# A change to a kernel

A Trainium2 kernel in raw Bass. Each change is traced through the code before it is run; then its result is given, and at the end why.

## The inputs

The reference program's inputs, by name, type and shape:

~~~text
L0_attn_hidden_states: float32 [2, 512, 512]
L0_attn_qkv_w: float32 [512, 1536]
L0_attn_qkv_b: float32 [1536]
L0_attn_out_w: float32 [512, 512]
L0_attn_out_b: float32 [512]
L0_ffn_W_gate: float32 [1376, 512]
L0_ffn_W_up: float32 [1376, 512]
L0_ffn_W_down: float32 [512, 1376]
L1_attn_Win: float32 [64, 512]
L1_attn_bin: float32 [64]
L1_attn_ln1_w: float32 [4, 64]
L1_attn_ln1_b: float32 [4, 64]
L1_attn_phz_re: float32 [4, 64]
L1_attn_phz_im: float32 [4, 64]
L1_attn_lc_re: float32 [4, 64]
L1_attn_lc_im: float32 [4, 64]
L1_attn_sc_lin: float32 [4, 64]
L1_attn_ln2_w: float32 [4, 64]
L1_attn_ln2_b: float32 [4, 64]
L1_attn_W1: float32 [4, 256, 64]
L1_attn_b1: float32 [4, 256]
L1_attn_W2: float32 [4, 64, 256]
L1_attn_b2: float32 [4, 64]
L1_attn_lnl_w: float32 [64]
L1_attn_lnl_b: float32 [64]
L1_attn_Wout: float32 [512, 64]
L1_attn_bout: float32 [512]
L1_ffn_w_gate: float32 [8, 170, 64]
L1_ffn_w_up: float32 [8, 170, 64]
L1_ffn_w_down: float32 [8, 64, 170]
~~~

## The kernel

This version passes the check below. Parts that the changes do not touch are left out, as marked.

~~~python
import numpy as np
import concourse.bass as bass
from concourse import mybir
f32 = mybir.dt.float32
f32r = mybir.dt.float32r
bf16 = mybir.dt.bfloat16
ALU = mybir.AluOpType
ACT = mybir.ActivationFunctionType
AX = mybir.AxisListType
P = 128
B, S, E, H = 2, 512, 512, 32
D = E // H
NT = S // P
KC = E // P
FC = 11
GROUPS = 8
ROWS = 48
HEAD_ROWS = ROWS + 2
PAIRS = 16
EPS = 1e-5
MASK_L, MASK_R = 652.0, -408.0
DEPTH, C1, F1 = 4, 64, 256
OCT, H8 = 8, 170
HID1 = OCT * H8
def oct_signs():
    s = np.zeros((8, 8, 8), np.float32)
    s[0, 0, 0] = 1.0
    for i in range(1, 8):
        s[0, i, i] = s[i, 0, i] = 1.0
        s[i, i, 0] = -1.0
    for a, b, c in [(1, 2, 3), (1, 4, 5), (1, 7, 6), (2, 4, 6), (2, 5, 7), (3, 4, 7), (3, 6, 5)]:
        for x, y, z in ((a, b, c), (b, c, a), (c, a, b)):
            s[x, y, z], s[y, x, z] = 1.0, -1.0
    return np.array([[s[i ^ k, i, k] for k in range(8)] for i in range(8)], np.float32)
A_TILES = [[(0, 3, 0)], [(0, 2, 0), (0, 0, 384)], [(0, 1, 0), (1, 1, 256)], [(1, 3, 0)], [(1, 2, 0), (1, 0, 384)]]
B_TILES = [[(0, 0, 0)], [(0, 1, 0), (0, 3, 384)], [(0, 2, 0), (1, 2, 256)], [(1, 0, 0)], [(1, 1, 0), (1, 3, 384)]]
PARTS = 5
TASKS = PARTS * GROUPS
LAG = 5
SCORE_SLOTS = TASKS + LAG
SLOTS = SCORE_SLOTS + FC + 1
U_DOWN, U_OUT = 34, 45
UNITS = U_OUT + KC
Q_UNIT, K_UNIT, V_UNIT = (0, 8, 12, 18), (1, 9, 13, 19), 2
FFN_UNIT = [6, 7, 10, 11, 14, 15, 16, 17] + list(range(20, 34))
IN_FRONT = 3 * KC
FILL = 6
TRIPLES = (U_DOWN - FILL) * KC
JOBS = U_DOWN - KC
QK_OF = {**{u: (0, c) for c, u in enumerate(Q_UNIT)}, **{u: (1, c) for c, u in enumerate(K_UNIT)}}
FFN_OF = {u: w for w, u in enumerate(FFN_UNIT)}
COPIED = [u for u in sorted(QK_OF) if u >= FILL]
def job(u):
    return u if u < V_UNIT else u - KC
LAST_DOWN = SCORE_SLOTS + FC
NORM_STATS, NORM_ROWS, NORM_TURN = SCORE_SLOTS + 3, SCORE_SLOTS + 5, SCORE_SLOTS + 7
def block_at(i, kt):
    return next((x, c) for x, blocks in enumerate(B_TILES) for i0, kt0, c in blocks if (i0, kt0) == (i, kt))
def triple_slot(k):
    return max(-1, (k - IN_FRONT) * SCORE_SLOTS // (TRIPLES - IN_FRONT))
def triples_in(s):
    return [k for k in range(TRIPLES) if triple_slot(k) == s]
def units_after(s):
    return [FILL + k // KC for k in triples_in(s - 1) if k % KC == KC - 1]
def unit_slot(u):
    return triple_slot(KC * (u - FILL) + KC - 1) if u >= FILL else -1
def raw_in_slot(s):
    return [u for u in range(RAW_HEAD, U_DOWN + RAW) if max(0, unit_slot(min(u - 9, U_DOWN - 1)) + 1) == s]
def split_in_slot(s):
    return [u for u in range(FILL, U_DOWN + SPLIT) if (unit_slot(u - SPLIT) + 1 + (u >= U_DOWN) if u - SPLIT >= FILL else 0) == s]
def rest_in_slot(s):
    return [u for u in sorted(QK_OF) if u >= FILL and unit_slot(u) + 4 == s]
def written_in(s):
    return [u for u in sorted(QK_OF) if u >= FILL and unit_slot(u) + 5 == s]
def read_in(s):
    return next((g for g in range(1, GROUPS) if (1 if g == 1 else max(PARTS * g - 5, unit_slot(K_UNIT[g // 2]) + 7)) == s), None)
def down_in(s):
    f = s - (SCORE_SLOTS + 1)
    return f if 0 <= f < FC else None
def parted_in(s):
    early = {SCORE_SLOTS - 5: 0, SCORE_SLOTS - 3: 1}
    f = down_in(s + 2)
    return early.get(s, f if f is not None and f >= 2 else None)
def context_in(s):
    return {LAST_DOWN - 1: (0, 1), LAST_DOWN: (2, 3)}.get(s, ())
def score_in(s):
    return divmod(s, PARTS) if s < TASKS else None
def prob_in(s):
    return divmod(s - LAG, PARTS) if 0 <= s - LAG < TASKS else None
def max_in(s):
    g, x = divmod(s, PARTS)
    j = {3: 2 * g, 0: 2 * g - 1}.get(x, -1)
    return j if 0 <= j < PAIRS else None
def pv_in(s):
    g, kt = divmod(s - 11, PARTS)
    return (g, kt) if s >= 11 and g < GROUPS and kt <= NT else None
def ctx_in(s):
    return (s - 16) // PARTS if s >= 16 and (s - 16) % PARTS == 0 and (s - 16) // PARTS < GROUPS else None
def turns_in(s):
    return {NORM_TURN: (0, 1), NORM_TURN + 1: (2, 3)}.get(s, ())
def turn_order():
    at = {}
    for s in range(SLOTS):
        if ctx_in(s) is not None:
            at["ctx", ctx_in(s)] = len(at)
        if max_in(s) is not None:
            at["max", max_in(s)] = len(at)
        for kc in turns_in(s):
            at["xn", kc] = len(at)
        for kc in context_in(s):
            at["ctxf", kc] = len(at)
    return at
TURN = turn_order()
TURNS = len(TURN)
def turn_banks():
    banks = list(range(KC))
    for b in range(B):
        banks += [x % 2 if kind in ("xn", "ctxf") else 0 for kind, x in TURN]
    banks += [2 * (kc % 2) for kc in range(KC)]
    return [(k, banks[:n].count(k)) for n, k in enumerate(banks)]
TURN_BANK = turn_banks()
HI_BY_ACT = FILL + 3
RAW_HEAD = 12
RAW, SPLIT = 4, 5
WARM = 10
COPIES = (50, 49)
def copies_in(b, s):
    at = [9 + 36 * n // COPIES[b] for n in range(COPIES[b])]
    return at.count(s)
X_OUT, X_BACK = (24, 25, 26, 27), (32, 33, 34, 35)
W_GATE, W_UP, W_DOWN = range(3)
FLAT = OCT * H8 * C1 // P
HCOLS = FC * P
SIGN = oct_signs()
PRE, ENTRY = 4, [("norm", 5), ("prep", 2), ("rows", 3), ("turn", 0, 1), ("turn", 1, 1), ("turn", 2, 1), ("turn", 3, 2), ("proj", 2)]
LAYER = [("var", 0, 3), ("spread", 0, 2), ("scan", 0, 4), ("unturn", 0, 3), ("conv", 0, 2),
         ("var", 1, 3), ("spread", 1, 1), ("mlp", 1, 0, 1), ("mlp", 1, 1, 1), ("mlpout", 1, 2)]
MORE = {("unturn", 2), ("unturn", 4), ("var", 5)}
LAST = [("var", 2 * DEPTH, 3), ("spread", 2 * DEPTH, 2), ("last", 0, 2), ("last", 1, 2), ("last", 2, 2), ("last", 3, 0)]
def items1():
    out = []
    for b in range(B):
        out += [("hid", b, f, m, half) for f in range(FC) for m in range(2) for half in range(2)]
        out += [("down", b, pr, f) for pr in range(2) for f in range(FC)]
    return out
def steps1():
    items = items1()
    seq, n = [], 0
    def take(k):
        nonlocal n
        for _ in range(k):
            if n < len(items):
                seq.append(("item", n, items[n]))
                n += 1
    take(PRE)
    for *step, k in ENTRY:
        seq.append(tuple(step))
        take(k)
    for l in range(DEPTH):
        for name, half, *rest in LAYER:
            seq.append((name, 2 * l + half, *rest[:-1]))
            take(rest[-1] + ((name, 2 * l + half) in MORE))
    for *step, k in LAST:
        seq.append(tuple(step))
        take(k)
    take(len(items))
    return seq
STEPS1 = steps1()
DOWN_HI = [unit_slot(U_DOWN - SPLIT + n) + 1 if n < SPLIT else min(SCORE_SLOTS - 3 + n, LAST_DOWN) for n in range(FC + KC)]
AHEAD, HS = 4, 4
TD_PART = 6
def down_number(b, pr, f):
    return FC * (2 * b + pr) + f
LAST_ROWS = down_number(B - 1, 1, FC - HS)
HALVES = (slice(0, E // 2), slice(E // 2, E))
def program(nc, A, out):
    at = [0]
    def sb(name, shape, dt, offset=None):
        size = int(np.prod(shape[1:])) * (2 if dt == bf16 else 4)
        if offset is None:
            offset = at[0]
            at[0] += (size + 31) // 32 * 32
        return nc.alloc_sbuf_tensor_at(name, shape, dt, offset=BASE + offset)
    BASE = (nc.sbuf_base + 31) // 32 * 32
# ... lines 185 to 187 left out
    seq_mean = sb("seq_mean", [P, B], f32)
    o_bias = at[0]
    rope_cos = sb("rope_cos", [P, S], f32)
    rope_sin = sb("rope_sin", [P, S], f32)
# ... lines 192 to 209 left out
    X = sb("X", [P, NT, E], f32)
# ... lines 211 to 227 left out
    V = sb("V", [P, NT, H * 32], f32)
# ... lines 229 to 233 left out
    probs_T = [[sb(f"probs_T{n}{x}", [P, 2, 512], f32, offset=o_pt0 + 4096 * x if n == 0 and x < 3 else o_pt + 4096 * (PARTS * n + x - 3))
                for x in range(PARTS)] for n in range(2)]
# ... lines 236 to 300 left out
    NORM = [(X, xn_first, XN1[0]), (x_next, xn_later[0], XN1[0]), (x_next, xn_later[1], XN1[0]), (X, xn_last, XN1[1])]
    def bank(name):
        return nc.alloc_psum_tensor(name, [P, 512], f32)[:, :]
    score_ps = nc.alloc_psum_tensor("score_ps", [P, 2, 512], f32)
    scoreT_ps = nc.alloc_psum_tensor("scoreT_ps", [P, 2, 512], f32)
    one_turn_ps = bank("one_turn_ps")
    ctx_ps = bank("ctx_ps")
# ... lines 308 to 311 left out
    V_BANKS = [scoreT_ps[:, 0, :], scoreT_ps[:, 1, :], ctx_ps, one_turn_ps]
    out_ps = [proj_ps[1], ctx_ps, proj_ps[0], one_turn_ps]
    OUT_TILES = (3, 0, 1, 2)
# ... lines 315 to 318 left out
    LAST_BANKS = [[entry_ps, spread_ps], [small_ps, chain_ps]]
    mlp_silu = [re_state, im_state, re_rows, im_rows]
    def sem(name):
        return nc.alloc_semaphore(name)
# ... lines 323 to 434 left out
    x2_d = nc.dram_tensor("x2_scratch", (B, NT, P, E), f32, kind="Internal").ap()
    tern_d = [nc.dram_tensor(f"tern{w}", (2, P * FLAT), f32, kind="Internal").ap() for w in range(3)]
    rows_d = [[nc.dram_tensor(f"rows{t}{b}", (KC, 8, HEAD_ROWS, S), f32, kind="Internal").ap() for t in range(2)] for b in range(B)]
    arr_d = [nc.dram_tensor(f"arranged{w}", shape, f32, kind="Internal").ap() for w, shape in
             enumerate(((E, HCOLS), (E, HCOLS), (HCOLS, E)))]
    def block_of(w, i, k, rows, width):
        return (0 if SIGN[i, k] > 0 else P * FLAT) + (i ^ k) * rows * width
# ... lines 442 to 458 left out
    ARRANGE = arrangement()
    def wide(ap, n):
        return ap.unsqueeze(1).broadcast_to([P, n, ap.shape[-1]])
    def F32(t):
        return t.bitcast(f32)
    def unit_free(n):
        b, u = divmod(n, UNITS)
        if V_UNIT <= u < FILL:
            return (v_used, (KC - 1) * b + u - V_UNIT + 1) if u < FILL - 1 else (v_done, NT * (b + 1))
        if u < U_DOWN:
            return proj_done, JOBS * b + job(u) + 1
        if u < U_OUT:
            return down_used, FC * b + u - U_DOWN + 1
        return out_used, KC * b + u - U_OUT + 1
    def rope_job(b, u):
        return 8 * b + 2 * QK_OF[u][1] + QK_OF[u][0]
    def written(b, t, c, x):
        return rows_d[b][t][c][:, 2 + D * x:2 + D * x + D, :].rearrange("h d s -> d h s")
    def hi_by_act(n):
        u = n % UNITS
        return u < HI_BY_ACT or u >= U_DOWN
    def copied(b, key):
        return turn_released(use(b, key))
    def turn_released(n):
        k, before = TURN_BANK[n]
        return turn_free[k], before + 1
    def turn_bank(n):
        return turn_ps[TURN_BANK[n][0]]
    def turn_done(n):
        return turn_free[TURN_BANK[n][0]]
    def job_bank(u):
        return first_ps[job(u)] if job(u) < 2 else proj_ps[job(u) % 2]
    def norm_use(k, kc):
        return kc if k == 0 else use(k - 1, ("xn", kc)) if k <= B else KC + TURNS * B + kc
    def use(b, key):
        return KC + TURNS * b + TURN[key]
    def released(b, u):
        return job_released(b, job(u))
    def job_released(b, n):
        copied_jobs = [job(u) for u in COPIED]
        if n in copied_jobs:
            return rope_copied, len(COPIED) * b + copied_jobs.index(n) + 1
        return proj_free, (JOBS - len(COPIED)) * b + sum(k not in copied_jobs for k in range(n + 1))
    with nc.Block() as block:
        @block.sync
        def _(sp):
# ... lines 505 to 509 left out
            def load(b, u):
                n = b * UNITS + u
                if n >= 2 * UNITS:
                    return
                if n >= RAW:
                    sp.wait_ge(unit_ready, n - RAW + 1)
                sp.dma_start(raw[n % RAW][:, :], w_dram[n % UNITS]).then_inc(raw_in[n % RAW], 16)
            def write_rows(b, u):
                t, c = QK_OF[u]
                r = rope_job(b, u)
                sp.wait_ge(rows_hi_ready, r + 1)
                for x in ((0, 2), (0, 1))[t]:
                    sp.dma_start(written(b, t, c, x), F32(rows_hi[t][:, :])).then_inc(rows_stored, 16)
                sp.wait_ge(rows_lo_ready, r + 1)
                sp.dma_start(written(b, t, c, (1, 2)[t]), F32(rows_lo[t][:, :])).then_inc(rows_stored, 16)
            def read_rows(b, g):
                n = GROUPS * b + g
                c, h = g // 2, 4 * (g % 2)
                sp.wait_ge(rows_stored, 96 * (KC * b + c + 1))
                if g == 0:
                    sp.wait_ge(edges_in, 32 * (b + 1))
                if n >= 3:
                    sp.wait_ge(scoreT_done, PARTS * (n - 2))
                for t, stack in enumerate((q_st, k_st)):
                    for hh in range(2):
                        sp.dma_start(F32(stack[n % 3][64 * hh:64 * hh + HEAD_ROWS, :, :]),
                                     rows_d[b][t][c][h + hh:h + 4:2].rearrange("p r s -> r p s")).then_inc(stack_in[n % 3], 16)
            def write_edges(b):
                for t in range(2):
                    sp.dma_start(rows_d[b][t][:, :, 0:2, :], A["edges"][t]).then_inc(edges_in, 16)
# ... lines 540 to 587 left out
            assert not copies
            sp.wait_ge(arranged, 16 * len(ARRANGE))
            sp.wait_ge(turned_ready, 8 * B)
            sp.wait_ge(pv_done, GROUPS * B)
            for dst, src in ((w1T[:, :, :], A["w1T"]), (w2T[:, :, :, :], A["w2T"]), (woT[:, :], A["woT"]), (bout[:, :], A["bout"].partition_broadcast(P))):
                sp.dma_start(dst, src).then_inc(small1_in, 16)
# ... lines 594 to 609 left out
        def _(pool):
            nc.gpsimd.memset(half[:, :], -0.5).then_inc(ones_set, 1)
            nc.gpsimd.memset(V[:, :, :], 1.0).then_inc(ones_set, 1)
            def split(n):
                if not hi_by_act(n):
                    pool.wait_ge(raw_in[n % RAW], 16 * (n // RAW + 1))
                    if n >= SPLIT:
                        pool.wait_ge(*unit_free(n - SPLIT))
                    nc.gpsimd.tensor_scalar(w_hi[n % SPLIT][:, :], raw[n % RAW][:, :], 1.0, 0.0, ALU.mult, ALU.add).then_inc(hi_done, 1)
                pool.wait_ge(hi_done, n + 1)
                nc.gpsimd.tensor_tensor(w_lo[n % SPLIT][:, :], raw[n % RAW][:, :], F32(w_hi[n % SPLIT][:, :]),
                                        ALU.subtract).then_inc(unit_ready, 1)
            def rope_lo(b, u):
                t, r = QK_OF[u][0], rope_job(b, u)
                pool.wait_ge(rows_hi_ready, r + 1)
                if r >= 2:
                    pool.wait_ge(rows_stored, 96 * (r // 2))
                nc.gpsimd.tensor_tensor(rows_lo[t][:, :], turned_rows[t][:, :], F32(rows_hi[t][:, :]), ALU.subtract).then_inc(rows_lo_ready, 1)
            def join_maxima(b, j):
                pool.wait_ge(part_ready, TASKS * b + PARTS * (j // 2) + (3, 5)[j % 2])
                if PAIRS * b + j == 0:
                    pool.wait_ge(cols_set, 1)
                if PAIRS * b + j >= 2:
                    b0, j0 = divmod(PAIRS * b + j - 2, PAIRS)
                    pool.wait_ge(turned, use(b0, ("max", j0)) + 1)
                maxima = row_max[:, j % 2, :].rearrange("p (t h) -> p t h", t=NT)
                hi, lo = (max_cols[:, j % 2, :, x:34:32] for x in range(2))
                nc.gpsimd.tensor_scalar(hi, maxima, 1.0, 0.0, ALU.mult, ALU.add).then_inc(max_hi, 1)
                pool.wait_ge(max_hi, PAIRS * b + j + 1)
                nc.gpsimd.tensor_tensor(lo, maxima, F32(hi), ALU.subtract).then_inc(max_ready, 1)
            def keep_causal(b, s):
                g, x = prob_in(s)
                pool.wait_ge(probs_ready, TASKS * b + s - LAG + 1)
                for _, _, c in B_TILES[x]:
                    block = probs_T[g % 2][x][:, :, c:c + P]
                    m = nc.gpsimd.affine_select(out=block, in_=block, pattern=[[0, 2], [1, P]], compare_op=ALU.is_ge, fill=0.0,
                                                base=0, channel_multiplier=-1)
                m.then_inc(probs_masked, 1)
# ... lines 648 to 652 left out
                def step(ins):
                    steps[0] += 1
                    ins.then_inc(ph_step, 1)
                    pool.wait_ge(ph_step, steps[0])
# ... lines 657 to 674 left out
            def norm_rstd(k):
                pool.wait_ge(mv_ready, NT * (k + 1))
                nc.gpsimd.tensor_scalar(var_eps0[:, :], mean_var[:, :, 1], EPS, 1.0, ALU.add, ALU.mult).then_inc(eps_added, 1)
                pool.wait_ge(eps_added, k + 2)
                nc.gpsimd.tensor_tensor(rstd[:, :], var_eps0[:, :], half[:, 0:NT], ALU.pow).then_inc(rstd_ready, 1)
# ... lines 680 to 715 left out
            def table_start(l):
                if l == 2:
                    pool.wait_ge(centred, 1)
                if l >= 3:
                    pool.wait_ge(conv_done, l - 2)
                nc.gpsimd.tensor_scalar(rotation[l % 3][:, :, 0], polar_v[:, 4:6, l], 1.0, 0.0, mult, add).then_inc(tab_step, 1)
            def table_double(l, e):
                m, T = 1 << e, rotation[l % 3]
                base = l * (1 + 4 * 9) + 1 + 4 * e
                pool.wait_ge(tab_step, base)
                nc.gpsimd.tensor_scalar(tab_a[:, :, 0:m], T[:, :, 0:m], T[:, 0, m - 1:m], 1.0, mult, mult).then_inc(tab_step, 1)
                nc.gpsimd.tensor_scalar(tab_b[:, :, 0:m], T[:, :, 0:m], T[:, 1, m - 1:m], 1.0, mult, mult).then_inc(tab_step, 1)
                pool.wait_ge(tab_step, base + 2)
                nc.gpsimd.tensor_tensor(T[:, 0, m:2 * m], tab_a[:, 0, 0:m], tab_b[:, 1, 0:m], sub).then_inc(tab_step, 1)
                nc.gpsimd.tensor_tensor(T[:, 1, m:2 * m], tab_b[:, 0, 0:m], tab_a[:, 1, 0:m], add).then_inc(tab_step, 1)
# ... lines 731 to 749 left out
            for step in STEPS1:
                if step[0] != "item":
                    chain = step[0]
                if step[0] == "item":
                    _, n, it = step
                    nxt = items1()[n + AHEAD] if n + AHEAD < len(items1()) else None
                    if nxt and nxt[0] == "down":
                        _, b, pr, f = nxt
                        d = down_number(b, pr, f)
                        pool.wait_ge(hs1_hi, d + 1)
                        nc.gpsimd.tensor_tensor(hsL[d % HS][:, :], hidden1_T[:, f, 256 * pr:256 * pr + 256], F32(hsH[d % HS][:, :]),
                                                sub).then_inc(hs1_ready, 1)
                    if todo and nxt and nxt[0] == "hid" and chain not in ("proj", "conv", "mlpout", "var"):
                        l, e = todo.pop(0)
                        table_start(l) if e < 0 else table_double(l, e)
# ... lines 765 to 768 left out
                elif step in (("spread", 0), ("conv", 2)):
                    l = 2 if step[0] == "spread" else 3
                    todo += [(l, -1)] + [(l, e) for e in range(9)]
        @block.tensor
        def _(pe):
            def turn(b, key, blocks):
                n = use(b, key)
                if TURN_BANK[n][1]:
                    pe.wait_ge(turn_done(n), TURN_BANK[n][1])
                for c, src in enumerate(blocks):
                    m = nc.tensor.transpose(turn_bank(n)[:, c * P:(c + 1) * P], src, ident[:, :])
                m.then_inc(turned, 1)
            def passes(acc, lh, ll, rh, rl, first, last):
                nc.tensor.matmul(acc, lh, rh, start=first, stop=False)
                nc.tensor.matmul(acc, ll, rh, start=False, stop=False)
                return nc.tensor.matmul(acc, lh, rl, start=False, stop=last)
            def unit(b, u):
                n = UNITS * b + u
                return w_hi[n % SPLIT], w_lo[n % SPLIT]
            def max_turn(b, j):
                pe.wait_ge(max_ready, PAIRS * b + j + 1)
                if PAIRS * b + j == 0:
                    pe.wait_ge(ident_rounded, 1)
                n = use(b, ("max", j))
                if TURN_BANK[n][1]:
                    pe.wait_ge(turn_done(n), TURN_BANK[n][1])
                for qt in range(NT):
                    m = nc.tensor.matmul(turn_bank(n)[0:34, qt * P:(qt + 1) * P], max_cols[:, j % 2, qt, :], ident_r[:, :], start=True, stop=True)
                m.then_inc(turned, 1)
            def stacks(b, j, hh):
                n = (GROUPS * b + j // 2) % 3
                rows = slice(64 * hh, 64 * hh + HEAD_ROWS)
                return q_st[n][rows, j % 2, :], k_st[n][rows, j % 2, :]
            def scores(b, g, x):
                for part, (i, qt, c) in enumerate(A_TILES[x]):
                    for hh in range(2):
                        q, k = stacks(b, 2 * g + i, hh)
                        m = nc.tensor.matmul(score_ps[:, hh, c:c + (qt + 1) * P], q[:, qt * P:(qt + 1) * P], k[:, 0:(qt + 1) * P],
                                             start=part == 0, stop=True, skip_group_check=part > 0)
                m.then_inc(score_done, 1)
            def scores_T(b, g, x):
                for part, (i, kt, c) in enumerate(B_TILES[x]):
                    for hh in range(2):
                        q, k = stacks(b, 2 * g + i, hh)
                        m = nc.tensor.matmul(scoreT_ps[:, hh, c:c + S - kt * P], k[:, kt * P:(kt + 1) * P], q[:, kt * P:],
                                             start=part == 0, stop=True, skip_group_check=part > 0)
                m.then_inc(scoreT_done, 1)
            def norm_turn(k, chunks=range(KC)):
                pe.wait_ge(xn_ready, NT * (k + 1))
                for kc in chunks:
                    n = norm_use(k, kc)
                    if TURN_BANK[n][1]:
                        pe.wait_ge(turn_done(n), TURN_BANK[n][1])
                    for t in range(NT):
                        m = nc.tensor.transpose(turn_bank(n)[:, t * P:(t + 1) * P], NORM[k][1][:, t, kc * P:(kc + 1) * P], ident[:, :])
                    m.then_inc(turned, 1)
            def job_part(b, u, kc):
                if kc == 0:
                    pe.wait_ge(unit_ready, UNITS * b + u + 1)
                    if job(u) >= 2:
                        pe.wait_ge(*job_released(b, job(u) - 2))
                    elif b:
                        pe.wait_ge(gate4_ready, NT * (b - 1) + job(u) + 1)
                wh, wl = unit(b, u)
                c = slice(kc * P, (kc + 1) * P)
                m = passes(job_bank(u), wh[:, c], wl[:, c], xn_hi[:, kc, :], xn_lo[:, kc, :], kc == 0, kc == KC - 1)
                if kc == KC - 1:
                    m.then_inc(proj_done, 1)
            def fill(b, s):
                for k in triples_in(s):
                    job_part(b, FILL + k // KC, k % KC)
            pe.wait_ge(ones_set, 2)
            for n in range(WARM):
                nc.tensor.matmul(proj_ps[1][:, 0:P], V[:, 0, 0:P], V[:, 0, 0:P], start=True, stop=True)
            pe.wait_ge(ident_in, 16)
            for t in range(NT):
                pe.wait_ge(xn_ready, t + 1)
                for kc in range(KC):
                    m = nc.tensor.transpose(turn_bank(norm_use(0, kc))[:, t * P:(t + 1) * P], xn_first[:, t, kc * P:(kc + 1) * P], ident[:, :])
                    if t == NT - 1:
                        m.then_inc(turned, 1)
            for b in range(B):
                for u in (Q_UNIT[0], K_UNIT[0]):
                    for kc in range(KC):
                        if u == 0:
                            n0 = norm_use(b, kc)
                            pe.wait_ge(*turn_released(n0))
# ... lines 856 to 858 left out
                for kc in range(KC):
                    if b == 0 and kc == 1:
                        pe.wait_ge(ones_set, 2)
                        pe.wait_ge(asum_ready, 3)
                        nc.tensor.matmul(proj_ps[1][:, 0:3], V[:, 0, 0:P], abs_sums[:, :], start=True, stop=True).then_inc(tot_ready, 1)
                    pe.wait_ge(unit_ready, UNITS * b + V_UNIT + kc + 1)
                    wh, wl = unit(b, V_UNIT + kc)
# ... lines 866 to 875 left out
                for s in range(SLOTS):
                    if score_in(s):
                        g, x = score_in(s)
                        if s == 0:
                            pe.wait_ge(v_written, NT * (b + 1))
                            pe.wait_ge(*job_released(b, 1))
                        if x == 0:
                            n = GROUPS * b + g
                            pe.wait_ge(stack_in[n % 3], 64 * (n // 3 + 1))
                        if s:
                            pe.wait_ge(part_ready, TASKS * b + s)
                        scores(b, g, x)
                    if prob_in(s):
                        g, x = prob_in(s)
                        if x in (0, 2):
                            pe.wait_ge(*copied(b, ("max", 2 * g + x // 2)))
                        if s > LAG:
                            pe.wait_ge(probs_ready, TASKS * b + s - LAG)
                        scores_T(b, g, x)
                    fill(b, s)
                    if max_in(s) is not None:
                        max_turn(b, max_in(s))
                    if context_in(s):
                        for kc in context_in(s):
                            turn(b, ("ctxf", kc), [ctx_rows[:, t, kc * P:(kc + 1) * P] for t in range(NT)])
                    if down_in(s) is not None:
                        f = down_in(s)
                        pe.wait_ge(hs_ready, FC * b + f + 1)
                        pe.wait_ge(unit_ready, UNITS * b + U_DOWN + f + 1)
                        if f == 0:
                            pe.wait_ge(probs_ready, TASKS * (b + 1))
                        wh, wl = unit(b, U_DOWN + f)
                        for t in range(NT):
                            c = slice(t * P, (t + 1) * P)
                            m = passes(down_ps[t], hsh[f % 2][:, c], hsl[f % 2][:, c], wh[:, :], wl[:, :], f == 0, f == FC - 1)
                        m.then_inc(down_used, 1)
                    if ctx_in(s) is not None:
                        g = ctx_in(s)
                        pe.wait_ge(ctx_copied, GROUPS * b + g + 1)
                        turn(b, ("ctx", g), [ctx_sums[:, t * P:(t + 1) * P] for t in range(NT)])
                    if pv_in(s) and pv_in(s)[1] < NT:
                        g, kt = pv_in(s)
                        if kt == 0:
                            pe.wait_ge(probs_masked, TASKS * b + PARTS * (g + 1))
                            pe.wait_ge(v_written, NT * (b + 1))
                            if GROUPS * b + g:
                                pe.wait_ge(ctx_copied, GROUPS * b + g)
                        for h in range(4):
                            x, c = block_at(h // 2, kt)
                            m = nc.tensor.matmul(ctx_ps[32 * h:32 * h + 32, kt * P:S], V[:, kt, (4 * g + h) * 32:(4 * g + h + 1) * 32],
                                                 probs_T[g % 2][x][:, h % 2, c:c + S - kt * P], start=kt == 0, stop=kt == NT - 1,
                                                 skip_group_check=True)
                        if kt == NT - 1:
                            m.then_inc(pv_done, 1)
                    if turns_in(s):
                        pe.wait_ge(*job_released(b, JOBS - 1))
                        norm_turn(b + 1, turns_in(s))
                for kc in range(KC):
                    pe.wait_ge(*copied(b, ("ctxf", kc)))
                    pe.wait_ge(unit_ready, UNITS * b + U_OUT + kc + 1)
                    wh, wl = unit(b, U_OUT + kc)
                    for x, i in enumerate(OUT_TILES):
                        if kc == 0 and x == 2:
                            pe.wait_ge(*copied(b, ("ctxf", KC - 2)))
                            pe.wait_ge(*copied(b, ("ctxf", KC - 1)))
                        c = slice(i * P, (i + 1) * P)
                        m = passes(out_ps[x], ctx_hi[:, kc, c], ctx_lo[:, kc, c], wh[:, :], wl[:, :], kc == 0, kc == KC - 1)
                        if x == NT - 1:
# ... lines 944 to 946 left out
            def hidden_item(n, b, f, mm, halfway):
# ... lines 948 to 966 left out
                for kc in range(2 * halfway, 2 * halfway + 2):
                    lhs = T[:, kc, f * P:(f + 1) * P]
                    nc.tensor.matmul(hid1_ps[u % 4], lhs, xh[:, kc, :], start=kc == 0, stop=False)
                    m = nc.tensor.matmul(hid1_ps[u % 4], lhs, xl[:, kc, :], start=False, stop=kc == KC - 1)
                if halfway:
                    m.then_inc(hid1_done, 1)
            def down_product(b, pr, f, t):
                d, c = down_number(b, pr, f), slice(t * P, (t + 1) * P)
                nc.tensor.matmul(down1_ps[(pr + b) % 2][t], hsH[d % HS][:, c], down_w1[:, f, :], start=f == 0, stop=False)
                return nc.tensor.matmul(down1_ps[(pr + b) % 2][t], hsL[d % HS][:, c], down_w1[:, f, :], start=False, stop=f == FC - 1)
            def down_item(b, pr, f):
                d = down_number(b, pr, f)
# ... lines 979 to 994 left out
            for step in STEPS1:
# ... lines 996 to 1007 left out
                elif kind == "prep":
                    pe.wait_ge(summed, DEPTH + 1)
                    m = nc.tensor.matmul(small_ps[:, 16:17 + DEPTH], centre_m[:, :], b2sum[:, :], start=True, stop=True)
                    m.then_inc(biases_done, 1)
                elif kind == "proj":
# ... lines 1013 to 1024 left out
                elif kind == "conv":
                    l = step[1] // 2
                    pe.wait_ge(conv_done, l + 1)
                    nc.tensor.matmul(chain_ps, centre_s[:, l, :], y_rows[:, :], start=False, stop=True, skip_group_check=True).then_inc(centred, 1)
                elif kind == "var":
                    q = step[1]
# ... lines 1031 to 1062 left out
                elif kind == "last":
# ... lines 1064 to 1067 left out
                    for b in range(B):
                        rows = slice(64 * b, 64 * b + 64)
                        nc.tensor.matmul(LAST_BANKS[i % 2][b], act_rows[rows, i * P:(i + 1) * P], woT[rows, :], start=True, stop=True)\
                            .then_inc(last_proj_done, 1)
        @block.scalar
        def _(act):
            def copy_out(n, dst):
                act.wait_ge(turned, n + 1)
                return nc.scalar.activation(dst, turn_bank(n)[:, :], ACT.Copy)
            def max_out(b, j):
                n, g = use(b, ("max", j)), GROUPS * b + j // 2
                act.wait_ge(turned, n + 1)
                for hh in range(2):
                    m = nc.scalar.activation(q_st[g % 3][64 * hh:64 * hh + 2, j % 2, :], turn_bank(n)[32 * hh:32 * hh + 2, :], ACT.Copy)
                m.then_inc(turn_done(n), 1)
            def rope_hi(b, u):
                t, r = QK_OF[u][0], rope_job(b, u)
                act.wait_ge(turned_ready, r + 1)
                if r >= 2:
                    act.wait_ge(rows_stored, 96 * (r // 2))
                nc.scalar.activation(rows_hi[t][:, :], turned_rows[t][:, :], ACT.Copy).then_inc(rows_hi_ready, 1)
            def rope_copy(b, u):
                (t, c), r = QK_OF[u], rope_job(b, u)
                ps, bias = job_bank(u), qk_bias[:, 4 * t + c:4 * t + c + 1]
                act.wait_ge(proj_done, JOBS * b + job(u) + 1)
                act.wait_ge(turned_ready, r - 1)
                nc.scalar.activation(by_cos[t][:, :], ps[:, :], ACT.Identity, bias=bias)
                nc.scalar.activation(by_sin[t][0:64, :], ps[64:128, :], ACT.Identity, bias=bias[64:128])
                nc.scalar.activation(by_sin[t][64:128, :], ps[0:64, :], ACT.Identity, bias=bias[0:64]).then_inc(rope_copied, 1)
            def load_rows(w, T, done, chunks):
                for kc in chunks:
                    act.dma_start(F32(T[:, kc, :]), arr_d[w][kc * P:(kc + 1) * P, :]).then_inc(done, 16)
            def magnitudes():
                act.wait_ge(wc_in, 48)
                for w in range(3):
                    nc.scalar.activation(tern_over[w][:, :], tern_w[w][:, :], ACT.Abs, accum_out=abs_sums[:, w:w + 1]).then_inc(asum_ready, 1)
            def norm_hi(k, chunks=range(KC)):
                for kc in chunks:
                    copy_out(norm_use(k, kc), NORM[k][2][0][:, kc, :]).then_inc(xh_ready, 1)
            def split_hi(n):
                act.wait_ge(raw_in[n % RAW], 16 * (n // RAW + 1))
                if n >= SPLIT:
                    act.wait_ge(*unit_free(n - SPLIT))
                act.wait_ge(hi_done, n)
                nc.scalar.activation(w_hi[n % SPLIT][:, :], raw[n % RAW][:, :], ACT.Copy).then_inc(hi_done, 1)
            def ffn_tanh(b, u):
                w = FFN_OF[u]
                if w % 2 == 0:
                    n = FC * b + w // 2
                    act.wait_ge(proj_done, JOBS * b + job(u) + 1)
                    if n:
                        act.wait_ge(*(released(b, FFN_UNIT[w - 2]) if w else released(b - 1, FFN_UNIT[-2])))
                    nc.scalar.activation(gate_tanh[:, :], proj_ps[job(u) % 2][:, :], ACT.Tanh, scale=0.5).then_inc(tanh_ready, 1)
# ... lines 1121 to 1126 left out
            for b in range(B):
# ... lines 1128 to 1130 left out
                split_hi(UNITS * b + FILL)
                rope_hi(b, K_UNIT[0])
                for u in range(FILL + 1, HI_BY_ACT):
                    split_hi(UNITS * b + u)
# ... lines 1135 to 1138 left out
                                         V_BANKS[i].rearrange("p (h d) -> p h d", d=D), ACT.Copy).then_inc(v_written, 1)
                if b == 0:
                    for w in range(3):
                        act.wait_ge(tern_ready, w + 1)
                        nc.scalar.activation(tern_pos[w][:, :], F32(tern_neg[w][:, :]), ACT.Copy, scale=-1.0).then_inc(wp_ready, 1)
                for s in range(SLOTS):
                    if prob_in(s):
                        g, x = prob_in(s)
                        n = GROUPS * b + g
                        if x == 0 and n >= 2:
                            act.wait_ge(pv_done, n - 1)
                        if x == 0 and g == 0:
                            act.wait_ge(*((combined, 2 * NT * b) if b else (tern_stored, 96)))
                        act.wait_ge(scoreT_done, TASKS * b + s - LAG + 1)
                        nc.scalar.activation(probs_T[g % 2][x][:, :, :], scoreT_ps[:, :, :], ACT.Exp, scale=0.25).then_inc(probs_ready, 1)
                    if pv_in(s) and pv_in(s)[1] == NT:
                        g = pv_in(s)[0]
                        act.wait_ge(pv_done, GROUPS * b + g + 1)
                        if g:
                            act.wait_ge(turned, use(b, ("ctx", g - 1)) + 1)
                        nc.scalar.activation(ctx_sums[:, :], ctx_ps[:, :], ACT.Copy).then_inc(ctx_copied, 1)
                    for u in units_after(s):
                        if u in FFN_OF:
                            ffn_tanh(b, u)
                        else:
                            rope_copy(b, u)
                    for u in units_after(s - 2):
                        if u in QK_OF:
                            rope_hi(b, u)
                    if max_in(s) is not None:
                        max_out(b, max_in(s))
                    if parted_in(s) is not None:
                        f = parted_in(s)
                        if f == 0:
# ... lines 1173 to 1185 left out
                    norm_hi(b + 1, turns_in(s))
                    if b == B - 1 and s == SCORE_SLOTS:
                        act.wait_ge(scoreT_done, TASKS * (b + 1))
                        act.wait_ge(arranged, 16 * len(ARRANGE))
                        load_rows(W_GATE, gate_w1, tg_in, range(KC))
                        load_rows(W_UP, up_w1, tu_in, range(2, KC))
# ... lines 1192 to 1209 left out
            for step in STEPS1:
                kind = step[0]
                if kind == "item":
                    _, n, it = step
                    if it[0] == "hid" and it[3] == 0 and it[4] == 1:
# ... lines 1215 to 1219 left out
                        nc.scalar.activation(t1[f % 2][:, :], hid1_ps[2 * n1 % 4], ACT.Silu, scale=scales[:, 0:1]).then_inc(silu1_made, 1)
                    nxt = items1()[n + AHEAD] if n + AHEAD < len(items1()) else None
                    if nxt and nxt[0] == "down":
                        _, b, pr, f = nxt
# ... lines 1224 to 1228 left out
                    if it[0] == "down" and it[3] == FC - 1:
                        _, b, pr, f = it
                        final = b == B - 1 and pr == 1
                        if not final:
                            act.wait_ge(down1_used, down_number(b, pr, f) + 1)
                        act.wait_ge(hid1_made, FC * (b + 1))
# ... lines 1235 to 1271 left out
        def _(dve):
            def minus_hi(n, dst, hi):
                nc.vector.tensor_tensor(dst, turn_bank(n)[:, :], F32(hi), ALU.subtract).then_inc(turn_done(n), 1)
# ... lines 1275 to 1287 left out
            def norm_stats(k):
                if k in (1, 2):
                    dve.wait_ge(xb_in, 16 * k)
                if k:
                    dve.wait_ge(xn_ready, NT * k)
                for t in range(NT):
                    nc.vector.bn_stats(stat[:, t, :], NORM[k][0][:, t, :]).then_inc(stats, 1)
                for t in range(NT):
                    dve.wait_ge(stats, NT * k + t + 1)
                    nc.vector.bn_aggr(mean_var[:, t, :], stat[:, t, :]).then_inc(mv_ready, 1)
            def first_stats(t):
                dve.wait_ge(x_in[t], 16)
                nc.vector.bn_stats(stat[:, t, :], X[:, t, :]).then_inc(stats, 1)
                dve.wait_ge(stats, t + 1)
                nc.vector.bn_aggr(mean_var[:, t, :], stat[:, t, :]).then_inc(mv_ready, 1)
            def first_rows(t):
                dve.wait_ge(mv_ready, t + 1)
                dve.wait_ge(rstd_ready, t // 2 + 1)
                nc.vector.tensor_scalar(xn_first[:, t, :], X[:, t, :], mean_var[:, t, 0:1], rstd[:, t:t + 1],
                                        ALU.subtract, ALU.mult).then_inc(xn_ready, 1)
            def norm_rows(k):
                dve.wait_ge(mv_ready, NT * (k + 1))
                dve.wait_ge(rstd_ready, k + 2)
                for t in range(NT):
                    nc.vector.tensor_scalar(NORM[k][1][:, t, :], NORM[k][0][:, t, :], mean_var[:, t, 0:1], rstd[:, t:t + 1],
                                            ALU.subtract, ALU.mult).then_inc(xn_ready, 1)
            def norm_lo(k, chunks=range(KC)):
                for kc in chunks:
                    dve.wait_ge(xh_ready, KC * k + kc + 1)
                    minus_hi(norm_use(k, kc), NORM[k][2][1][:, kc, :], NORM[k][2][0][:, kc, :])
# ... lines 1318 to 1331 left out
            def rope_first(b, u):
                (t, c), r = QK_OF[u], rope_job(b, u)
                ps, bias = job_bank(u), qk_bias[:, 4 * t + c:4 * t + c + 1]
                dve.wait_ge(proj_done, JOBS * b + job(u) + 1)
                if r >= 2:
                    dve.wait_ge(turned_ready, r - 1)
                nc.vector.scalar_tensor_tensor(out=by_cos[t][:, :], in0=ps[:, :], scalar=bias, in1=rope_cos[:, :],
                                               op0=ALU.add, op1=ALU.mult).then_inc(cos_ready, 1)
                nc.vector.scalar_tensor_tensor(out=by_sin[t][0:64, :], in0=ps[64:128, :], scalar=bias[64:128], in1=rope_sin[64:128, :],
                                               op0=ALU.add, op1=ALU.mult).then_inc(sin_half, 1)
                nc.vector.scalar_tensor_tensor(out=by_sin[t][64:128, :], in0=ps[0:64, :], scalar=bias[0:64], in1=rope_sin[0:64, :],
                                               op0=ALU.add, op1=ALU.mult).then_inc(proj_free, 1)
            def rope_times(b, u):
                (t, c), r = QK_OF[u], rope_job(b, u)
                dve.wait_ge(*released(b, u))
                nc.vector.tensor_tensor(by_cos[t][:, :], by_cos[t][:, :], rope_cos[:, :], ALU.mult).then_inc(cos_ready, 1)
                nc.vector.tensor_tensor(by_sin[t][:, :], by_sin[t][:, :], rope_sin[:, :], ALU.mult).then_inc(sin_half, 1)
            def rope_second(b, u):
                (t, c), r = QK_OF[u], rope_job(b, u)
                dve.wait_ge(cos_ready, r + 1)
                dve.wait_ge(sin_half, r + 1)
                dve.wait_ge(*released(b, u))
                if r >= 2:
                    dve.wait_ge(rows_lo_ready, r - 1)
                nc.vector.tensor_tensor(turned_rows[t][:, :], by_cos[t][:, :], by_sin[t][:, :], ALU.subtract if u in COPIED else ALU.add)\
                    .then_inc(turned_ready, 1)
            def first_ropes(b):
                for u in (Q_UNIT[0], K_UNIT[0]):
                    rope_first(b, u)
                    rope_second(b, u)
            def bias_sums(b):
                for x, i in enumerate(OUT_TILES):
                    dve.wait_ge(bias_step, 2 * NT * b + x + 1)
                    nc.vector.scalar_tensor_tensor(out=X[:, i, :], in0=down_tanh[i][:, :], scalar=0.25, in1=X[:, i, :],
                                                   op0=ALU.mult, op1=ALU.add).then_inc(bias_step, 1)
# ... lines 1367 to 1373 left out
            for b in range(B):
# ... lines 1375 to 1393 left out
                for s in range(SLOTS):
                    if score_in(s):
                        row_maxima(b, s)
                    if ctx_in(s) is not None:
# ... lines 1398 to 1405 left out
                        nc.vector.reciprocal(rinv[:, :], c3[:, :, D]).then_inc(rinv_ready, 1)
                        dve.wait_ge(rinv_ready, GROUPS * b + g + 1)
                        nc.vector.tensor_tensor(ctx_rows[:, :, g * 64:(g + 1) * 64].rearrange("p t (h d) -> p t h d", d=D),
                                                c3[:, :, 0:D].rearrange("p (t h) d -> p t h d", t=NT),
# ... lines 1410 to 1460 left out
            def step_done(ins):
                steps[0] += 1
                ins.then_inc(conv_step, 1)
                dve.wait_ge(conv_step, steps[0])
# ... lines 1465 to 1485 left out
            def chain_biases():
                dve.wait_ge(biases_done, 1)
                nc.vector.tensor_copy(b2c[:, :], small_ps[:, 16:17 + DEPTH]).then_inc(biases_made, 1)
            def centre_input():
                w = winR[:, :, 64:128]
                dve.wait_ge(win_in, 16)
                nc.vector.tensor_reduce(win_mean[:, :], w, AX.X, ALU.add).then_inc(win_step, 1)
                dve.wait_ge(win_step, 1)
                nc.vector.tensor_scalar(win_mean[:, :], win_mean[:, :], 1.0 / C1, None, ALU.mult).then_inc(win_step, 1)
                dve.wait_ge(win_step, 2)
                nc.vector.tensor_tensor(w, w, win_mean[:, :].unsqueeze(2).broadcast_to([P, KC, C1]), ALU.subtract).then_inc(win_step, 1)
            def normed(q):
                dve.wait_ge(spread_done, q + 1)
                dve.wait_ge(c_ready, q + 1)
                nc.vector.tensor_tensor(unit_rows[:, :], c_rows[:, :], spread_ps[:, :], ALU.mult).then_inc(unit_made, 1)
            def finish(t):
                b, i = divmod(t, NT)
                if t == 0:
                    dve.wait_ge(xb_in, 32)
                dve.wait_ge(gate1_ready, t + 1)
                dve.wait_ge(last_kept, 2 * i + b + 1)
                nc.vector.tensor_tensor(last_rows[b][:, i, :], last_rows[b][:, i, :], gate1[b][:, i, :], ALU.mult).then_inc(last_gated, 1)
                dve.wait_ge(last_gated, t + 1)
                nc.vector.tensor_tensor(X2[b][:, i, :], X2[b][:, i, :], last_rows[b][:, i, :], ALU.add).then_inc(fin, 1)
            def finish_halves():
                b, i, t = B - 1, NT - 1, B * NT - 1
                dve.wait_ge(last_kept, B * NT)
                for x, half in enumerate(HALVES):
                    dve.wait_ge(gate1_ready, t + x + 1)
                    nc.vector.tensor_tensor(last_rows[b][:, i, half], last_rows[b][:, i, half], gate1[b][:, i, half], ALU.mult).then_inc(last_gated, 1)
                    dve.wait_ge(last_gated, t + x + 1)
                    nc.vector.tensor_tensor(X2[b][:, i, half], X2[b][:, i, half], last_rows[b][:, i, half], ALU.add).then_inc(fin, 1)
# ... lines 1518 to 1654 left out
def kernel(**inputs):
    import concourse.bacc as bacc
    from concourse.bass_utils import run_bass_kernel_spmd
    nc = bacc.Bacc("TRN2", target_bir_lowering=False, num_devices=1)
    arrays = {name: np.ascontiguousarray(a) for name, a in {**layout(inputs), **constants()}.items()}
    A = {name: nc.dram_tensor(name, a.shape, mybir.dt.from_np(a.dtype), kind="ExternalInput").ap() for name, a in arrays.items()}
    out = nc.dram_tensor("out", (B, NT, P, E), f32, kind="ExternalOutput").ap()
    program(nc, A, out)
    r = run_bass_kernel_spmd(nc, [arrays], core_ids=[0])
    return r.results[0]["out"].reshape(B, S, E)
~~~

## The check

Each version is built for the chip and then run in the instruction-level simulator with its race detector on. The run must end, and the outputs must be finite and agree with the reference within bounds. A version can fail by a data race, a semaphore race, a deadlock, NaN or inf, wrong values, a read of memory that it has not written, or a refusal by the build. The simulator fills memory that was never written with NaN and refuses most reads of bytes that still belong to an earlier tile.

## Change 1, to the kernel above

~~~diff
--- before.py
+++ after.py
@@ -36,7 +36,7 @@
 B_TILES = [[(0, 0, 0)], [(0, 1, 0), (0, 3, 384)], [(0, 2, 0), (1, 2, 256)], [(1, 0, 0)], [(1, 1, 0), (1, 3, 384)]]
 PARTS = 5
 TASKS = PARTS * GROUPS
-LAG = 5
+LAG = 4
 SCORE_SLOTS = TASKS + LAG
 SLOTS = SCORE_SLOTS + FC + 1
 U_DOWN, U_OUT = 34, 45
@@ -57,7 +57,7 @@
 def block_at(i, kt):
     return next((x, c) for x, blocks in enumerate(B_TILES) for i0, kt0, c in blocks if (i0, kt0) == (i, kt))
 def triple_slot(k):
-    return max(-1, (k - IN_FRONT) * SCORE_SLOTS // (TRIPLES - IN_FRONT))
+    return DEAL[k]
 def triples_in(s):
     return [k for k in range(TRIPLES) if triple_slot(k) == s]
 def units_after(s):
@@ -73,7 +73,7 @@
 def written_in(s):
     return [u for u in sorted(QK_OF) if u >= FILL and unit_slot(u) + 5 == s]
 def read_in(s):
-    return next((g for g in range(1, GROUPS) if (1 if g == 1 else max(PARTS * g - 5, unit_slot(K_UNIT[g // 2]) + 7)) == s), None)
+    return next((g for g in range(1, GROUPS) if (1 if g == 1 else max(PARTS * g - 10 + LAG, unit_slot(K_UNIT[g // 2]) + 7)) == s), None)
 def down_in(s):
     f = s - (SCORE_SLOTS + 1)
     return f if 0 <= f < FC else None
@@ -91,13 +91,35 @@
     g, x = divmod(s, PARTS)
     j = {3: 2 * g, 0: 2 * g - 1}.get(x, -1)
     return j if 0 <= j < PAIRS else None
+PV_VISITS = ((0,), (1, 2, 3))
+PV_FIRST = LAG + 6
 def pv_in(s):
-    g, kt = divmod(s - 11, PARTS)
-    return (g, kt) if s >= 11 and g < GROUPS and kt <= NT else None
+    g, x = divmod(s - PV_FIRST, PARTS)
+    return (g, PV_VISITS[x]) if 0 <= g < GROUPS and x < len(PV_VISITS) else None
+def pv_copied_in(s):
+    g, x = divmod(s - PV_FIRST, PARTS)
+    return g if 0 <= g < GROUPS and x == len(PV_VISITS) else None
 def ctx_in(s):
-    return (s - 16) // PARTS if s >= 16 and (s - 16) % PARTS == 0 and (s - 16) // PARTS < GROUPS else None
+    g, x = divmod(s - PV_FIRST, PARTS)
+    return g if 0 <= g < GROUPS and x == 3 else None
+def deal():
+    held = [43 * (score_in(s) is not None) + 33 * (prob_in(s) is not None) + 22 * (max_in(s) is not None) + 53 * (ctx_in(s) is not None)
+            + (sum((14, 86, 64, 43, 22)[kt + 1] for kt in (-1, *pv_in(s)[1])) if pv_in(s) else 0) for s in range(SCORE_SLOTS)]
+    triple = 70
+    length = (triple * (TRIPLES - IN_FRONT) + sum(held)) / SCORE_SLOTS
+    at, room = [-1] * IN_FRONT, 0
+    for s in range(SCORE_SLOTS):
+        room += length - held[s]
+        while len(at) < TRIPLES and room >= triple / 2:
+            k = len(at)
+            if k % KC == 0 and at[k - KC - 1] >= max(s - 1, 0):
+                break
+            at.append(s)
+            room -= triple
+    return at + [SCORE_SLOTS - 1] * (TRIPLES - len(at))
 def turns_in(s):
     return {NORM_TURN: (0, 1), NORM_TURN + 1: (2, 3)}.get(s, ())
+DEAL = deal()
 def turn_order():
     at = {}
     for s in range(SLOTS):
@@ -835,8 +857,13 @@
                 if kc == KC - 1:
                     m.then_inc(proj_done, 1)
             def fill(b, s):
-                for k in triples_in(s):
+                triples = triples_in(s)
+                for n, k in enumerate(triples):
+                    if n == len(triples) - 1 and max_in(s) is not None:
+                        max_turn(b, max_in(s))
                     job_part(b, FILL + k // KC, k % KC)
+                if not triples and max_in(s) is not None:
+                    max_turn(b, max_in(s))
             pe.wait_ge(ones_set, 2)
             for n in range(WARM):
                 nc.tensor.matmul(proj_ps[1][:, 0:P], V[:, 0, 0:P], V[:, 0, 0:P], start=True, stop=True)
@@ -893,8 +920,6 @@
                             pe.wait_ge(probs_ready, TASKS * b + s - LAG)
                         scores_T(b, g, x)
                     fill(b, s)
-                    if max_in(s) is not None:
-                        max_turn(b, max_in(s))
                     if context_in(s):
                         for kc in context_in(s):
                             turn(b, ("ctxf", kc), [ctx_rows[:, t, kc * P:(kc + 1) * P] for t in range(NT)])
@@ -913,19 +938,20 @@
                         g = ctx_in(s)
                         pe.wait_ge(ctx_copied, GROUPS * b + g + 1)
                         turn(b, ("ctx", g), [ctx_sums[:, t * P:(t + 1) * P] for t in range(NT)])
-                    if pv_in(s) and pv_in(s)[1] < NT:
-                        g, kt = pv_in(s)
-                        if kt == 0:
+                    if pv_in(s):
+                        g, tiles = pv_in(s)
+                        if 0 in tiles:
                             pe.wait_ge(probs_masked, TASKS * b + PARTS * (g + 1))
                             pe.wait_ge(v_written, NT * (b + 1))
                             if GROUPS * b + g:
                                 pe.wait_ge(ctx_copied, GROUPS * b + g)
-                        for h in range(4):
-                            x, c = block_at(h // 2, kt)
-                            m = nc.tensor.matmul(ctx_ps[32 * h:32 * h + 32, kt * P:S], V[:, kt, (4 * g + h) * 32:(4 * g + h + 1) * 32],
-                                                 probs_T[g % 2][x][:, h % 2, c:c + S - kt * P], start=kt == 0, stop=kt == NT - 1,
-                                                 skip_group_check=True)
-                        if kt == NT - 1:
+                        for kt in tiles:
+                            for h in range(4):
+                                x, c = block_at(h // 2, kt)
+                                m = nc.tensor.matmul(ctx_ps[32 * h:32 * h + 32, kt * P:S], V[:, kt, (4 * g + h) * 32:(4 * g + h + 1) * 32],
+                                                     probs_T[g % 2][x][:, h % 2, c:c + S - kt * P], start=kt == 0, stop=kt == NT - 1,
+                                                     skip_group_check=True)
+                        if NT - 1 in tiles:
                             m.then_inc(pv_done, 1)
                     if turns_in(s):
                         pe.wait_ge(*job_released(b, JOBS - 1))
@@ -1151,8 +1177,8 @@
                             act.wait_ge(*((combined, 2 * NT * b) if b else (tern_stored, 96)))
                         act.wait_ge(scoreT_done, TASKS * b + s - LAG + 1)
                         nc.scalar.activation(probs_T[g % 2][x][:, :, :], scoreT_ps[:, :, :], ACT.Exp, scale=0.25).then_inc(probs_ready, 1)
-                    if pv_in(s) and pv_in(s)[1] == NT:
-                        g = pv_in(s)[0]
+                    if pv_copied_in(s) is not None:
+                        g = pv_copied_in(s)
                         act.wait_ge(pv_done, GROUPS * b + g + 1)
                         if g:
                             act.wait_ge(turned, use(b, ("ctx", g - 1)) + 1)
~~~

### Trace

1. The diff, hunk by hunk.
- `LAG = 4`: SCORE_SLOTS 44, SLOTS 56, LAST_DOWN 55; `prob_in` covers slots 4..43.
- `triple_slot` returns `DEAL[k]`: moves `triples_in`, `unit_slot` and the slots of loads, splits, rope work and row writes.
- `read_in`: first term becomes 5g − 6; touches `stack_in`, `scoreT_done`, `rows_stored`.
- `pv_in`, `pv_copied_in`, `ctx_in`, `deal`: PV_FIRST = 10; PV in slots 5g+10 (kt 0) and 5g+11 (kt 1..3), copy in 5g+12, ctx turn in 5g+13 (was 5g+16). `ctx_in` feeds the unchanged `turn_order`, hence TURN and TURN_BANK.
- `fill`: calls `max_turn` before the slot's last triple, or alone; touches `turned`, `turn_free`, turn bank 0.
- The separate `max_turn` call after `fill` is removed.
- PE PV block loops over `tiles`; `ctx_ps`, `probs_masked`, `ctx_copied`, `pv_done`.
- ScalarE copy of `ctx_ps` into `ctx_sums` is keyed on `pv_copied_in`.

2. `deal()` by hand. Every name it calls is defined above `DEAL = deal()`. TRIPLES = 28·4 = 112, IN_FRONT = 12. Sum of `held`: 40·43 + 40·33 + 16·22 + 7·53 + 7·(100+143) = 1720 + 1320 + 352 + 371 + 1701 = 5464. length = (7000 + 5464)/44 = 283.3. Triples per slot: s0 12–14; s1 15–18; s2 19 (break, at[15] = 1); s3 20–23; s4 24–27; s5 28–30; s6 31–33; s7 34–35; s8 36–39; s9 40–42; s10 43; s11 44; s12 45–47; s13 48–49. Any missing tail would be padded with slot 43, so DEAL has 112 entries and all indices resolve. `unit_slot`: units 6–8 at −1, 9→1, 10→2, 11→3, 12→4, 13→6, 14→7, 15→8, 16→10, 17→12.

3. Does the new deal make `job_part` wait on a release that comes later? At kc 0 it waits `job_released(b, job(u) - 2)`. From slot 1 on, the break keeps a unit from starting until the unit two back ended at least two slots earlier. Example: unit 13 starts in s5 (k 28), unit 11 ended in s3 and ScalarE handles it through `units_after(4)`. The VectorE side of the FFN release is left out. The printed side is in order.

4. `read_in`: g1 → 1; g2 → max(4, 1+7) = 8; g3 → max(9, 8) = 9; g4 → max(14, 13) = 14; g5 → 19. These slots are distinct, so `next` drops none of them. g2 needs `rows_stored` ≥ 192, reached by `written_in` of unit 8 (slot 4) and unit 9 (slot 6), and is consumed at score slot 10. g3 reuses stack 0 behind `sp.wait_ge(scoreT_done, PARTS * (n - 2))` = 5, which PE reaches in slot 8. That wait guards the overwrite of the stack.

5. LAG against the maxima. `max_in` gives j = 2g at slot 5g+3 and j = 2g+1 at slot 5g+5. `prob_in` has x = 0 at 5g+4 and x = 2 at 5g+6, each waiting `copied(b, ("max", ...))`. Both maxima are turned one slot earlier, and ScalarE's `max_out` sits in that earlier slot. For g = 0: max 0 in s3, used s4; max 1 in s5, used s6.

6. The move of `max_turn` into `fill`. It is called once per slot: at `n == len(triples) - 1`, or by `if not triples`. Its waits (`max_ready`, `ident_rounded`, `turn_done`) are inside the function and travel with it. It can now sit between two `passes` groups of one job. Those accumulate in `proj_ps`, while the `start=True` matmuls go to `turn_bank(n)`. The Trainium skill, "PSUM — Partial Sum Buffer", states that a first matmul clears the written-bits only in the bank of its output. The definitions of `turn_ps` and `proj_ps` are left out. In the passing code the turn also fell between slots of one job's triples, with the job open, so the banks differ.

7. PV. g = 0 at s10 waits `probs_masked` ≥ 5; the last Exp of group 0 is at s8. kt 0 has `start=True` per 32-partition quadrant over columns 0:512; kt 1..3 add in s11, then `pv_done` = 1. The Trainium skill, "TensorE: Matmul & The Clock Gate", states that matmuls complete in program order, so the one increment on the last covers all twelve. ScalarE copies at s12 behind `pv_done`. The Exp of group 2 (s14) waits `pv_done` ≥ 1 before reusing `probs_T[0]`. Group 7 runs at 45, 46, 47, 48, inside 56 slots.

8. Do `ctx_in` and `max_in` now share a slot? Before, ctx slots were 16, 21, … (≡ 1 mod 5) and max slots ≡ 0 or 3. Now ctx slots are 13, 18, … ≡ 3. At s = 13: `ctx_in` = 0 and `max_in`: divmod(13, 5) = (2, 3), j = 4. They coincide for g = 0..5 (s 13..38).

9. Numbering in that slot. `turn_order` enters `at["ctx", ctx_in(s)]` before `at["max", max_in(s)]`. TURN: max0 0, max1 1, max2 2, max3 3, ctx0 4, max4 5. `use(0, key)` = 4 + TURN: ctx0 is n = 8, max4 is n = 9. Both kinds map to bank 0. Earlier uses of bank 0: use 0 (first norm, kc 0), then n = 4..7. So TURN_BANK[8] = (0, 5) and TURN_BANK[9] = (0, 6).

10. PE order in slot 13. The loop runs `scores`, `scores_T`, `fill(b, s)`, and only later `if ctx_in(s) is not None: ... turn(b, ("ctx", g), ...)`. With triples 48, 49, `fill` runs triple 48, then `max_turn(0, 4)`, which executes `pe.wait_ge(turn_done(n), TURN_BANK[n][1])`: `turn_free[0]` ≥ 6. An error in DEAL would not alter this, since `fill` calls `max_turn` in either branch.

11. What `turn_free[0]` can reach by then. One increment per use: `minus_hi` for use 0, and `max_out` for j = 0..3, total 5. `turned` stands at 8 (four first turns, four maxima). The sixth increment belongs to the consumer of use 8 or use 9. ScalarE's `max_out(0, 4)` waits `act.wait_ge(turned, n + 1)` = 10, which needs two more PE turns. The consumer of use 8 is VectorE's ctx block, whose wait and release lines are left out; the printed rest reads `c3`, the turned context. By the printed numbering, use 8 is produced at `turned` = 9, and both instructions that could raise `turned` lie behind the blocked PE wait. PE stops in slot 13 of batch 0 with `turn_free[0]` = 5, ScalarE stops at `max_out`, and no later increment can arrive.

12. Remaining places. `act.wait_ge(turned, use(b, ("ctx", g - 1)) + 1)` first applies at s17, past the stop. No buffer, bank or operand type is added, so space and legality are unchanged. `copies_in` spans slots 9..44, within SLOTS. The GpSimd, VectorE and SP slot loops are largely left out.

13. Weighing. Slots 0..12 show no unordered access in the printed lines: stacks, `probs_T` and `ctx_ps` each keep their guarding waits. The fault in steps 8–11 follows from program order on PE and the static TURN table, so it occurs on every schedule: the max turn of pair 4 waits for a release of bank 0 that follows the ctx turn placed after it in the same stream. The forecast is a deadlock at slot 13 of batch 0, before any output is produced.

Verdict before the run: it deadlocks (chance of passing: 3 in 100).

### Result

The version deadlocked.

~~~text
DeadlockException: Deadlock detected!
simulate(): machine quiescent with 21 timeline(s) still parked — deadlock:
  Core 0: PE waits for ACT, ACT waits for PE.
  Core 0: PE is stuck at I-2361 (Matmult, kernel.py:818): turn_free0 (Sem127) is 5 and must be >= 6. ACT I-5770 (Activation, kernel.py:1107) would add 1, but comes 1 instruction after I-5769, where ACT is stuck; 53 more instructions would add to it.
  Core 0: 
~~~

## Trying a fix

Steps 8 to 11 found this fault: PE's Matmult at line 818 is the max turn of pair 4, turn_free0 is 5 against 6, and ACT, likely in max_out(0, 4), waits for that turn. TURN must number the maxima before ctx, as PE now issues them.

~~~diff
--- before.py
+++ after.py
@@ -124,8 +124,8 @@
     at = {}
     for s in range(SLOTS):
+        if max_in(s) is not None:
+            at["max", max_in(s)] = len(at)
         if ctx_in(s) is not None:
             at["ctx", ctx_in(s)] = len(at)
-        if max_in(s) is not None:
-            at["max", max_in(s)] = len(at)
         for kc in turns_in(s):
             at["xn", kc] = len(at)
~~~

In slot 13 max4 becomes use 8 and waits for turn_free[0] at 5, which is reached; ctx0 becomes use 9 and waits for 6, which max_out supplies. All waits derive from TURN, so they follow. The new risk is that VectorE's ctx block now depends on ScalarE's max_out of the same slot; by the deal no rope_hi falls in slots 13, 18 and so on. Left-out slot loops, first reached after slot 13, may still hide a second fault. Chance of passing: 77 in 100.

The patched version passed the check.

The run confirms the patch: both batches end with outputs within bounds, though the patched version was not run on a chip. It cures the fault and keeps the change; the ctx turn now waits for `max_out` of its slot. Issuing the ctx turn before `fill`, with TURN left as it was, would also bring the two orders together; that was not run. Two phrases of the forecast are wrong: "All waits derive from TURN" fails for `ctx_copied`, and the left-out slot loops start at slot 0.

## Why change 1 failed

The deciding rule comes from the code: TURN must follow PE's issue order, because each user of a turn bank waits for the count of the uses of that bank numbered before it, and each consumer waits for `turned` to pass its own number. In the passing kernel PE also issued the max turn before the ctx turn, but ctx slots (16, 21, …) never met max slots (0 or 3 mod 5), so the order of the entries in `turn_order` did not matter.

The waits are explicit semaphores in program order, so a chip would hang too (not run); the Trainium skill, "Debugging Trainium Hangs", lists unsatisfiable waits as a cause of hangs.

The trace in hindsight. Steps 8 to 11 decided it, and they hold. Step 11 rested on the left-out VectorE wait and release for use 8; the message settles that doubt, since no release came and ScalarE stood one instruction before its own increment. Steps 3, 6 and 12 rested partly on left-out lines (the FFN release, the `turn_ps` and `proj_ps` definitions, the GpSimd, VectorE and SP loops). Step 3 also says that ScalarE handles unit 11, which the printed lines do not bear out: unit 11 is w = 3, and the printed body of `ffn_tanh` acts only on even w. The outcome does not turn on this. The failing run stopped in slot 13 with no earlier report. The patched version ran through the later slots and passed, so no second fault was hidden there from this check, and the deal of `deal()` passed as the change wrote it.

To carry over. When a change moves users that share a counted semaphore or bank, between slots or within one, check that the static numbering table orders them as the issuing engine does. Where the table is built slot by slot, as here, look first at the slots where two users now coincide.
